# A change to a kernel

A Trainium2 kernel in Tile. Each change is traced through the code before it is run; then its result is given, and at the end why.

## The inputs

From the reference program:

~~~python
kernel_name = 'mk_gnn_preln_d1_gnn_r16_14283c'
_drawn_inputs = setup_inputs
def setup_inputs(seed: int=0):
    np.random.seed(seed)
    _w = jnp.asarray
    def _rec_inputs():
        import jax
        import jax.numpy as jnp
        _gk = jax.random.key(seed)
        x = -0.000202 + 1 * jax.random.normal(jax.random.fold_in(_gk, 1), (6250, 128), jnp.float32)
        src = jax.random.randint(jax.random.fold_in(_gk, 2), (200000,), 0, 6250, jnp.int32)
        dst = jnp.minimum((6250 * jax.random.uniform(jax.random.fold_in(_gk, 3), (200000,)) ** 2.0).astype(jnp.int32), 99999)
        _o = jnp.argsort(dst, stable=True)
        src = src[_o]
        dst = dst[_o]
        return (x, src, dst)
    x, src, dst = _rec_inputs()
    def _L0_gnn_setup():
        import jax, jax.numpy as jnp
        import numpy as np
        N = 3125
        E = 50000
        DIN = 128
        H = 256
        DOUT = 128
        NEG_SLOPE = 0.01
        def _lin(key, din, dout):
            return jax.random.normal(key, (din, dout), jnp.float32) * (1.0 / np.sqrt(din))
        def _sage_conv(x, src, dst, Wl, bl, Wr):
            agg = jax.ops.segment_max(x[src], dst, num_segments=x.shape[0])
            agg = jnp.where(jnp.isfinite(agg), agg, 0.0)
            return agg @ Wl + bl + x @ Wr
        key = jax.random.key(seed)
        ks = jax.random.split(key, 10)
        return {'x': jax.random.normal(ks[0], (N, DIN), jnp.float32), 'edge_index': jax.random.randint(ks[1], (2, E), 0, N, dtype=jnp.int64), 'Wl1': _lin(ks[2], DIN, H), 'bl1': jnp.zeros((H,), jnp.float32), 'Wr1': _lin(ks[3], DIN, H), 'Wl2': _lin(ks[4], H, H), 'bl2': jnp.zeros((H,), jnp.float32), 'Wr2': _lin(ks[5], H, H), 'Wl3': _lin(ks[6], H, DOUT), 'bl3': jnp.zeros((DOUT,), jnp.float32), 'Wr3': _lin(ks[7], H, DOUT)}
    _L0_gnn_all = _L0_gnn_setup()
    _L0_gnn_in = {k: v for k, v in _L0_gnn_all.items() if k in ('Wl1', 'bl1', 'Wr1', 'Wl2', 'bl2', 'Wr2', 'Wl3', 'bl3', 'Wr3')}
    del _L0_gnn_all
    return {'x': x, 'src': src, 'dst': dst, 'L0_gnn_Wl1': _L0_gnn_in['Wl1'], 'L0_gnn_bl1': _L0_gnn_in['bl1'], 'L0_gnn_Wr1': _L0_gnn_in['Wr1'], 'L0_gnn_Wl2': _L0_gnn_in['Wl2'], 'L0_gnn_bl2': _L0_gnn_in['bl2'], 'L0_gnn_Wr2': _L0_gnn_in['Wr2'], 'L0_gnn_Wl3': _L0_gnn_in['Wl3'], 'L0_gnn_bl3': _L0_gnn_in['bl3'], 'L0_gnn_Wr3': _L0_gnn_in['Wr3']}
def setup_inputs(seed=0):
    import zlib
    import numpy as np
    out = dict(_drawn_inputs(seed))
    spreads = {'L0_gnn_bl1': (0.0, 0.27), 'L0_gnn_bl2': (0.0, 0.1), 'L0_gnn_bl3': (0.0, 0.285)}
    factors = {}
    for name, (base, spread) in spreads.items():
        noise = np.random.default_rng([zlib.crc32(name.encode()), seed]).standard_normal(out[name].shape)
        drawn = base * np.exp(spread * noise) if base else spread * noise
        out[name] = jnp.asarray(drawn.astype(out[name].dtype))
    for name, factor in factors.items():
        out[name] = (out[name] * factor).astype(out[name].dtype)
    return out
~~~

## The kernel

This version passes the check below. Parts that the changes do not touch are left out, as marked.

~~~python
import itertools
from contextlib import ExitStack
import concourse.bass as bass
import concourse.tile as tile
from concourse import mybir
from concourse._compat import with_exitstack
from concourse.masks import make_identity
F32 = mybir.dt.float32
F32R = mybir.dt.float32r
BF16 = mybir.dt.bfloat16
I32 = mybir.dt.int32
I16 = mybir.dt.int16
U8 = mybir.dt.uint8
AF = mybir.ActivationFunctionType
OP = mybir.AluOpType
AX = mybir.AxisListType
P = 128
BIG = 2.0**127
EPS = 1e-5
SLOPE = 0.01
# ... lines 21 to 28 stand in the diff
    (12, 10, 9, 8, 8, 7, 6, 6, 6, 5, 5, 4, 4, 4, 3, 3, 3, 2, 2, 1),
    (14, 13, 11, 9, 7, 6, 4, 3),
# ... lines 31 to 34 left out
FOLDS = ((14, 22), (16, 20), (22, 38), (32, 47), (16, 20))
NEAR, FIRST, HI = 20, 30, 11
LISTED = 0
NP = NEAR - LISTED
DEEP = (24, 24, 40, 48, 24)
XL = 4
LESS = {("n", 0): 24, ("n", 20): 40, ("n", 28): 32, ("w", 0): 48, ("w", 4): 32}
WINDOW = (48, 64)
HOT, HOTS, MORE = 1024, 6, 1
IDX, IDX3, PAIRS = 4, 2, 4
EARLY = 44
@with_exitstack
def kernel_body(ctx: ExitStack, tc: tile.TileContext, x, src, dst,
                    Wl1, bl1, Wr1, Wl2, bl2, Wr2, Wl3, bl3, Wr3, out):
    nc = tc.nc
    N, D = x.shape
    (E,) = src.shape
    H = Wl1.shape[1]
    assert D == P and H == 2 * P and Wl3.shape[1] == D
    NT = -(-N // R)
    NG = NT // 2
    TAIL = N - (NT - 1) * R
    assert NT == 50 and 2 * P <= 256
# ... lines 58 to 65 stand in the diff
    assert NT * P <= NONE < LEAF and LEAF + NT * P < PAST < 1 << 15
    WIDE = list(range(VT, HI))
    NARROW = list(range(FIRST, NT)) + list(range(HI, FIRST))
    NW, NN = len(WIDE), len(NARROW)
    GROUPS = (
# ... lines 71 to 75 left out
    EXTRA = [("x", v) for v in range(NV)]
    PLANES = [units + (EXTRA if k == 1 else []) for k, units in enumerate(GROUPS)]
    NK, XK = len(GROUPS), len(GROUPS)
    LISTS = ([("n", i) for i in range(NEAR)],) + GROUPS[1:] + (EXTRA[XL:],)
# ... lines 80 to 83 left out
    NL = len(LISTS)
    assert all(len(CAPS[k]) == len(LISTS[k]) and CAPS[k][0] <= FOLDS[k][0] <= FOLDS[k][1] < DEEP[k] for k in range(NL))
    dram = ctx.enter_context(tc.tile_pool(name="dram", bufs=1, space=bass.MemoryType.DRAM))
    const = ctx.enter_context(tc.tile_pool(name="const", bufs=1))
    psum = ctx.enter_context(tc.tile_pool(name="psum", bufs=1, space=bass.MemoryType.PSUM))
    main = ExitStack()
    keep = main.enter_context(tc.tile_pool(name="keep", bufs=1))
# ... lines 91 to 93 left out
    edge = fields.enter_context(tc.tile_pool(name="edge", bufs=1, side="right"))
    tables = [dram.tile([NT * P + 1, f], F32, name=f"table{i}") for i, f in enumerate(widths)]
# ... lines 96 to 98 left out
    pairs = [None] + [
        [dram.tile([P, 2, 2, f], F32, name=f"pair{i}_{g}") for g in range(NG)]
# ... lines 101 to 103 left out
    best = {
# ... lines 105 to 107 left out
    joined = {f: dram.tile([NV * P + 1, f], F32, name=f"joined{f}") for f in (D, H)}
    cols = dram.tile([P, T], I16, name="cols")
    ODD = [sum(w == "w" for w, _ in units) for units in PLANES]
# ... lines 111 to 119 left out
    def planes(layer, k):
        return [u for u in PLANES[k] if not layer or u[0] != "x" or u[1] < XL]
# ... lines 122 to 128 stand in the diff
        return across0[a // XB][:, a % XB, :] if layer == 0 else across[layer][a, :, :]
    sched = ExitStack()
# ... lines 131 to 138 stand in the diff
        for p0, p1 in parts:
            q.dma_start(t_sb[p0:p1, :], a[p0 * T : p1 * T].rearrange("(p t) -> p t", t=T))
    lanes(nc.scalar, srci, src, ((96, 112), (112, FULL)))
    nc.scalar.dma_start(srci[FULL:, :REST], src[FULL * T :].rearrange("(o t) -> o t", o=1))
    lanes(nc.sync, srci, src, ((0, 96),))
    iota_f = const.tile([P, P], F32, name="iota_f")
    nc.gpsimd.iota(iota_f, pattern=[[1, P]], base=0, channel_multiplier=0,
                   allow_small_or_imprecise_dtypes=True)
    part_f = const.tile([P, 1], F32, name="part_f")
    nc.gpsimd.iota(part_f, pattern=[[0, 1]], base=0, channel_multiplier=1,
                   allow_small_or_imprecise_dtypes=True)
# ... lines 150 to 159 left out
    ident = const.tile([P, P], F32, name="ident")
# ... lines 161 to 169 left out
    floor = const.tile([1, H], F32, name="floor")
    nc.vector.memset(floor, -BIG)
    zeros = const.tile([1, H], F32, name="zeros")
# ... lines 173 to 180 left out
    before = const.tile([P, P], F32, name="before")
    nc.vector.tensor_scalar(before, iota_f, part_f, None, op0=OP.is_gt)
    def load_x(b):
        a0, b1 = b * XB, min((b + 1) * XB, NT - 1)
        if b1 < (b + 1) * XB:
            nc.sync.dma_start(xs[b][:TAIL, XB - 1, :], x[(NT - 1) * R :, :])
        v = x[a0 * R : b1 * R, :].rearrange("(a b) d -> b a d", b=R)
        for p0, p1 in ((0, 96), (96, 112), (112, R)):
            nc.sync.dma_start(xs[b][p0:p1, : b1 - a0, :], v[p0:p1, :, :])
# ... lines 190 to 213 stand in the diff
    nc.tensor.matmul(below_p[:, 0, :], ones, hist, start=True, stop=True)
    nc.tensor.matmul(below_p[:, 1, :], before, hist, start=True, stop=True)
    tot_s = first.tile([P, NT], F32, name="tot_s")
    nc.vector.tensor_copy(tot_s, below_p[:, 0, :])
    win_f = first.tile([P, NT], F32, name="win_f")
# ... lines 219 to 239 left out
    nc.vector.tensor_scalar(used, part_f, float(R), None, op0=OP.is_lt)
# ... lines 241 to 251 left out
    def ln_stats(b):
        st = first.tile([P, XB, 6], F32, tag="st", name="st", bufs=2)
        mv[b] = first.tile([P, XB, 2], F32, tag="mv", name="mv", bufs=2)
        for i in range(XB):
            nc.vector.bn_stats(st[:R, i, :], xs[b][:R, i, :])
        for i in range(XB):
            nc.vector.bn_aggr(mv[b][:R, i, :], st[:R, i, :])
    def ln_root(b):
        rstd[b] = first.tile([P, XB], F32, tag="rstd", name="rstd", bufs=2)
        nc.scalar.activation(rstd[b][:R, :], mv[b][:R, :, 1], AF.Sqrt, bias=eps[:R, :], scale=1.0)
    def ln_factors(b):
        nc.vector.reciprocal(rstd[b][:R, :], rstd[b][:R, :])
        nm[b] = first.tile([P, XB], F32, tag="nm", name="nm", bufs=2)
        nc.vector.scalar_tensor_tensor(
            nm[b][:R, :], mv[b][:R, :, 0], -1.0, rstd[b][:R, :], op0=OP.mult, op1=OP.mult
        )
    def ln_rows(b):
        ln_factors(b)
        for i in range(XB):
            nc.vector.tensor_scalar(
                hs[b % 2][:R, i, :], xs[b][:R, i, :], rstd[b][:R, i : i + 1], nm[b][:R, i : i + 1],
                op0=OP.mult, op1=OP.add,
            )
# ... lines 275 to 277 left out
        prs[b] = pr = first.tile([P, XB // 2, 2, 2, D], F32R, tag="pr0", name="pr0", bufs=2)
        nc.scalar.copy(pr[:, :, :, 0, :], h.rearrange("p (i s) d -> p i s d", s=2))
    def ln_relu(b):
        nc.scalar.activation(hs[b % 2][:R], hs[b % 2][:R], AF.Relu)
        ln_keep(b)
    def ln_rows_relu(b):
        for i in range(XB):
            nc.scalar.activation(
                hs[b % 2][:R, i, :], xs[b][:R, i, :], AF.Relu, bias=nm[b][:R, i : i + 1], scale=rstd[b][:R, i : i + 1]
            )
        ln_keep(b)
    def ln_halves(b):
        pr = prs[b]
        nc.vector.tensor_sub(
            pr[:, :, :, 1, :], hs[b % 2].rearrange("p (i s) d -> p i s d", s=2), pr[:, :, :, 0, :].bitcast(F32)
        )
        nc.sync.dma_start(pairs0[b], pr.bitcast(F32))
    def ln_turn(b):
        h, hT = hs[b % 2], hTb[b % 2]
        for i in range(0, XB, 4):
            m = min(4, XB - i)
            p = psum.tile([P, 4, P], F32, tag="t", bufs=2, name="h0T_p")
            for c in range(m):
                nc.tensor.transpose(p[:, c, :], h[:, i + c, :], ident)
            nc.scalar.copy(hT[:, i : i + m, :R], p[:, :m, :R])
        nc.sync.dma_start(across0[b], hT)
# ... lines 304 to 319 left out
    def places(c0, c1):
        cs = slice(c0, c1)
        nc.vector.tensor_scalar(at_n[:, cs], sums_w[:, cs], 0.5, WIN / 2.0, op0=OP.mult, op1=OP.add)
        nc.vector.scalar_tensor_tensor(at_n[:, cs], win_f[:, cs], float(WIN), at_n[:, cs], op0=OP.mult, op1=OP.add)
        next_p = psum.tile([P, NT], F32, tag="t", bufs=2, name="next_p")
        nc.tensor.matmul(next_p[:, cs], next_m, at_n[:, cs], start=True, stop=True)
        nc.vector.tensor_copy(at_i[:, cs], at_n[:, cs])
        nc.vector.tensor_sub(count_n[:, cs], next_p[:, cs], at_n[:, cs])
        nc.vector.tensor_scalar(count_n[:, cs], count_n[:, cs], 0.0, None, op0=OP.max)
# ... lines 329 to 333 left out
    def row(u):
        w, i = u
        if w == "n":
            n = WINDOW[i >= NEAR]
            o, at = rows_n[:, i, :n], at_i[:, NARROW[i] : NARROW[i] + 1]
        elif i < NW:
            o, at = rows_w[:, i, :], at_i[:, WIDE[i] : WIDE[i] + 1]
        else:
            o, at = rows_w[:, i, :CUT], pos_i[:, i - NW : i - NW + 1]
        nc.gpsimd.indirect_dma_start(
            out=o, out_offset=None, in_=singly, in_offset=bass.IndirectOffsetOnAxis(ap=at, axis=0)
        )
    over = keep.tile([P, 9], F32, name="over")
    bad = keep.tile([P, 2], F32, name="bad")
    def sorted_check():
        shift = first.tile([P, P], F32, name="shift")
        nc.vector.tensor_scalar(shift, iota_f, part_f, 1.0, op0=OP.subtract, op1=OP.is_equal)
        ends_n = first.tile([P, 2], F32, name="ends_n")
        nc.vector.tensor_scalar(ends_n[:, 0:1], dsti[:, T - 1 :], 1.0, None, op0=OP.add)
        nc.vector.tensor_scalar(ends_n[:, 1:2], dsti[:, 0:1], 1.0, None, op0=OP.add)
        last_p = psum.tile([P, 1], F32, tag="t", bufs=2, name="last_p")
        nc.tensor.matmul(last_p, shift, ends_n[:, 0:1], start=True, stop=True)
        falls = first.tile([P, T], F32, tag="c_i", name="falls")
        nc.vector.tensor_tensor(falls[:, 1:], dsti[:, 1:], dsti[:, : T - 1], op=OP.is_lt)
        nc.vector.reduce_sum(bad[:, 1:2], falls[:, 1:], axis=AX.X)
        nc.vector.tensor_tensor(bad[:, 0:1], ends_n[:, 1:2], last_p, op=OP.is_lt)
# ... lines 360 to 372 left out
        nc.tensor.matmul(v_p, before, nrow, start=True, stop=False)
        nc.tensor.matmul(v_p, ones, pre, start=False, stop=True)
        iota_r = first.tile([P, NV * P], F32, tag="xs0", name="iota_r")
# ... lines 376 to 392 left out
        nc.vector.tensor_scalar(each, each, float(CUT), None, op0=OP.min)
# ... lines 394 to 401 left out
            under = first.tile([P, NV * P], F32, tag="xs1", name="under")
# ... lines 403 to 446 left out
    def load_b(b, name, pool):
        t = pool.tile([1, b.shape[0]], F32, name=name)
        nc.sync.dma_start(t, b.rearrange("(o f) -> o f", o=1))
        return t
    wr, wl, bias, bias3 = [], [], [], []
    def load_layer(i, keep_in, pool):
        wr.append(load_w((Wr1, Wr2, Wr3)[i], f"wr{i + 1}", keep_in))
        wl.append(load_w((Wl1, Wl2, Wl3)[i], f"wl{i + 1}", keep_in))
    def split_bias(i, keep_in, pool):
        b = bias[i]
        FO = b.shape[1]
        rest = pool.tile([1, H], F32, tag="rest", name="rest")
        b3 = pool.tile([1, 3, H], BF16, tag="b_parts", name="b_parts", bufs=3)
        nc.vector.tensor_copy(b3[:, 0, :FO], b)
        nc.vector.tensor_sub(rest[:, :FO], b, b3[:, 0, :FO])
        nc.vector.tensor_copy(b3[:, 1, :FO], rest[:, :FO])
        nc.vector.tensor_sub(b3[:, 2, :FO], rest[:, :FO], b3[:, 1, :FO])
        t = keep_in.tile([3, FO], BF16, name=f"bias3_{i}")
# ... lines 465 to 472 stand in the diff
    def more_consts():
        nc.vector.tensor_sub(offd, ones, ident)
        nc.vector.tensor_copy(ident_b, ident)
        nc.vector.tensor_scalar(upto, iota_f, part_f, None, op0=OP.is_ge)
    more_consts()
    turn_w = iter(ORDER)
# ... lines 479 to 547 stand in the diff
            c2, c4 = FOLDS[k]
            most = [
# ... lines 550 to 556 stand in the diff
    def bc(ap, shape):
        return ap.to_broadcast(shape)
    def rows_of(us):
        w, i = us[0]
        assert [u for u in us] == [(w, i + j) for j in range(len(us))]
# ... lines 562 to 580 left out
    def mask_rows(us, S):
        n, W = len(us), width_of(us)
        r = rows_of(us)
        past = S(0, I16, n, W)
        nc.vector.tensor_tensor(
            past, iota_f[:, None, :W].to_broadcast([P, n, W]), count_of(us)[:, :, None].to_broadcast([P, n, W]),
            op=OP.is_ge,
        )
        nc.vector.scalar_tensor_tensor(r[:, :, :W], past, float(PAST), r[:, :, :W], op0=OP.mult, op1=OP.max)
    def flag_rows(us, S):
# ... lines 591 to 597 stand in the diff
            nc.vector.tensor_scalar(ri, r[:, :, :J], float(NONE), None, op0=OP.min)
            nc.vector.tensor_scalar(g, ri, 8, None, op0=OP.arith_shift_right)
            nc.vector.tensor_tensor(b, one[:, None, :].to_broadcast([P, n, J]), g, op=OP.logical_shift_left)
# ... lines 601 to 632 left out
        n, W, most = len(us), width_of(us), DEEP[k]
# ... lines 634 to 653 left out
        nc.vector.reduce_sum(left, there, axis=AX.X)
# ... lines 655 to 659 left out
    def rank_rows(k, S, pool):
# ... lines 661 to 679 left out
        at = pool.tile([P, len(LISTS[0])], F32, tag="rank_f", name="rank_f")
        nc.vector.reduce_sum(at[:, :n], run.rearrange("p v n -> p n v"), axis=AX.X)
        at_r = pool.tile([P, len(LISTS[0])], I32, tag="rank_i", name="rank_i")
        nc.vector.tensor_scalar(at_r[:, :n], at[:, :n], -1.0, None, op0=OP.add)
        lo = pool.tile([P, len(LISTS[0])], I32, tag="rank_lo", name="rank_lo")
# ... lines 685 to 690 stand in the diff
        i = 0
        while i < n:
            w, j = LISTS[k][i]
            us = [(w, j)]
            while i + len(us) < n and LISTS[k][i + len(us)] == (w, j + len(us)) and not (w == "w" and j + len(us) == NW):
                us.append((w, j + len(us)))
            if w != "x" and not (w == "w" and j >= NW):
                nc.vector.tensor_scalar(has[:, : len(us)], count_of(us), 0.0, None, op0=OP.is_le)
                nc.vector.tensor_add(at[:, i : i + len(us)], at[:, i : i + len(us)], has[:, : len(us)])
            i += len(us)
        nc.vector.tensor_scalar(end_i[k], at[:, :n], float(n * P), None, op0=OP.add)
# ... lines 702 to 735 stand in the diff
        n = len(us)
        r = rows_of(us)
        t = S(0, I16, BATCH * n, J).rearrange("p (i u) j -> p i u j", i=BATCH)
        for i in range(BATCH):
            nc.vector.tensor_scalar(
                t[:, i, :, :], r[:, :, :J], ((g0 + i) << 8) | (s << 7), None, op0=OP.bitwise_xor
            )
        w = J
        while w % 4 == 0 and w > 8:
            w //= 2
            nc.vector.tensor_tensor(t[:, :, :, :w], t[:, :, :, :w], t[:, :, :, w : 2 * w], op=OP.min)
        nc.vector.tensor_reduce(
            least.rearrange("p u g -> p g u")[:, g0 : g0 + BATCH, :], t[:, :, :, :w], op=OP.min, axis=AX.X
        )
    stored = [0] * len(GROUPS)
    def lookups(us, least, s, pool, tags=("v", "v8")):
        n = len(us)
        wide = us[0][0] == "w"
# ... lines 754 to 759 left out
        while i < n:
# ... lines 761 to 768 left out
            nc.scalar.copy(part.rearrange("g (c k) -> g c k", k=P), p[:, :m, :])
            at = PLANES[k].index(us[i]) + (ODD[k] if s or us[i][0] != "w" else 0)
            nc.sync.dma_start(idx[k][:, at * P : (at + m) * P], part)
            stored[k] += m * P
# ... lines 773 to 783 stand in the diff
        return (v if dt == F32 else v.bitcast(dt)).rearrange("p (a b) -> p a b", b=b)
    def S_first(i, dt, a, b):
        return view(scratch[i], dt, a, b)
    near = keep.tile([P, 2], F32, name="near")
    nc.vector.scalar_tensor_tensor(near[:, 0:1], part_f, 1.0, used, op0=OP.add, op1=OP.mult)
    for q in range(1, -1, -1):
        nc.vector.tensor_scalar(near[:, q : q + 1], near[:, 0:1], -1.0, -float(q * P), op0=OP.mult, op1=OP.add)
# ... lines 791 to 825 stand in the diff
        hT_p = psum.tile([P, K, P], F32, tag="t", bufs=2, name="hT_p")
        for k in range(K):
            nc.tensor.transpose(hT_p[:, k, :], h[:, k * P : (k + 1) * P], ident)
        hT = hTs[a % len(hTs)]
        nc.scalar.copy(hT[:, :K, :R], hT_p[:, :, :R])
# ... lines 831 to 836 left out
    def keep_halves(layer, a, h, pr):
        if pr is None:
            return
        F = widths[layer]
# ... lines 841 to 878 left out
    def load_pair(layer, sweep, g):
        F = widths[layer]
        at = pair_of(layer, g)
# ... lines 882 to 896 left out
    hots, gone, slots, turn_o = {}, {}, {}, [0]
# ... lines 898 to 905 left out
        t, of = idx_q[layer, k, g], 0
        tag = hot_tag()
        pool, n = (work, HOTS) if tag == "hot" else (later, MORE)
        hot = pool.tile([P, HOT], F32R, tag=tag, name="hot", bufs=n)
# ... lines 910 to 938 left out
    def products(step, s, p):
        layer, k, g, (_, w, c, odd_u) = step
        alone = odd_u is not None
        pr = pair_q[layer, sweep_of[layer, k], g][s]
        K = widths[layer] // P
        c0, pw = next(q for q in parts_of(layer, k) if q[0] <= c < q[0] + q[1] // P)
        hot = hots[layer, k, g, c0, s]
# ... lines 946 to 958 left out
    def maxima(step, s, p, acc):
        layer, k, g, (c, w, _, odd_u) = step
        if widths[layer] // P == 2:
            of, to = p[:, :, :w], acc[:, :, c * P : c * P + w]
        else:
            of, to = p.rearrange("p h c -> p (h c)")[:, :w], acc[:, 0, c * P : c * P + w]
# ... lines 965 to 968 left out
    maxed = []
    SYNC = mybir.DependencyInfo(mybir.DependencyClass.Sync, mybir.DependencyReason.DATA)
    class Listed:
        def __init__(self, layer, k):
# ... lines 973 to 975 left out
            self.to = best[self.F, k]
            self.seq = [(q, j) for q, m in enumerate(CAPS[k]) for j in range(-sum(fold_n[k]) if q == 0 else 0, m)]
            self.n = 4
            self.tiles, self.lets = {}, {}
        def group(self, q, j):
# ... lines 981 to 988 stand in the diff
                return
            assert here_now[0] >= listed_at[self.k]
            self.lets[key] = let = ring.tile([P, 4], I32, tag="let", name="let", bufs=14)
            nc.scalar.activation(let[:, : of.shape[1]], of, AF.Identity, scale=1.0)
# ... lines 993 to 997 left out
        def gather(self, t):
            q, j = self.seq[t]
            b, i = self.block(q, j)
            if i == 0:
                self.tiles[q, b, j < 0] = ring.tile([P, self.B, self.F], F32, tag="g", name="g", bufs=RING)
            _, key, at, final = self.group(q, j)
            let = self.lets.pop(key) if at == self.n - 1 or final else self.lets[key]
            got = nc.gpsimd.indirect_dma_start(
# ... lines 1006 to 1013 stand in the diff
                nc.vector.tensor_max(g[:h, :n, :], g[:h, :n, :], g[:h, w - n : w, :])
                w -= n
        def folded(self, parts, m):
            g, h = self.tiles[0, parts, True], P // parts
# ... lines 1018 to 1028 left out
        def maximum(self, t):
            q, j = self.seq[t]
            if j < 0:
                parts, i = self.block(q, j)
# ... lines 1033 to 1052 left out
    class Node:
# ... lines 1054 to 1077 left out
        def merge(self):
            K = self.K
# ... lines 1080 to 1118 left out
    class Joined:
# ... lines 1120 to 1138 left out
        def merge(self, v):
            K = self.K
# ... lines 1141 to 1149 left out
        def send(self, v):
            K, F = self.K, self.F
            p = psum.tile([P, K, P], F32, tag="t", bufs=2, name="jT_p")
            for i in range(K):
                nc.tensor.transpose(p[:, i, :], self.acc[:, i, v * P : (v + 1) * P], ident)
            t = node.tile([P, H], F32, tag="joined_v", name="joined_v", bufs=1)
            nc.scalar.copy(t[:, :F], p.rearrange("p k f -> p (k f)"))
            nc.sync.dma_start(joined[F][v * P : (v + 1) * P, :], t[:, :F])
    steps, begins, ends_at = [], [], {}
    SWEEPS = {0: ((0,), (1,), (2,), (3,)), 1: ((0, 1), (2,), (3,)), 2: ((0, 1), (2,), (3,))}
    sweep_of = {(layer, k): i for layer in range(3) for i, ks in enumerate(SWEEPS[layer]) for k in ks}
    for layer in range(3):
# ... lines 1162 to 1181 left out
    def plan(t, rank, f):
        agenda.setdefault((t, rank), []).append(f)
    LET, FRESH, TURN, MAXIMA, REST, LINEAR, MERGE, SOONER, GATHER, FETCH = range(10)
    LEAD = 2
    accs = {}
    def S_acc(i, dt, a, b):
        return view(acc_t[i // 2][:, 1, i % 2 * 12 * P :], dt, a, b)
# ... lines 1189 to 1200 stand in the diff
        for part in [list(p) for _, p in itertools.groupby(us, key=lambda u: u[0])]:
            chores.append((2.0, lambda part=part: mask_rows(part, S_acc)))
            chores.append((len(part) * (1.6 if part[0][0] == "w" else .5), lambda part=part: flag_rows(part, S_acc)))
            for i in range(0, len(part), 4):
                chores.append((len(part[i : i + 4]) * DEEP[k] / 18, lambda k=k, i0=i0 + i, p=part[i : i + 4]: pick_rows(k, i0, p, S_acc)))
# ... lines 1206 to 1210 left out
    def late_lookups(us, s):
        got = {}
        for g0 in range(0, NG, BATCH):
            def part(g0=g0):
                if g0 == 0:
                    got[0] = made.tile([P, len(us), NG], I16, tag="least", name="least", bufs=2)
# ... lines 1217 to 1219 left out
    parts_at = [0]
# ... lines 1221 to 1228 left out
    cuts = -(-len(LISTS[2]) // 8)
# ... lines 1230 to 1239 left out
    def spread(n0, n1, t0, t1):
        total, done = sum(c for c, _ in chores[n0:n1]), 0.0
        for n in range(n0, n1):
            c, f = chores[n]
            t = t0 + int((t1 - t0) * done / total)
            plan(t, MAXIMA, f)
            chore_us[t] = chore_us.get(t, 0.0) + c
# ... lines 1247 to 1257 stand in the diff
        end = begins[layer + 1]
# ... lines 1259 to 1264 left out
        layer, k, g, (_, w, _, odd_u) = steps[t]
# ... lines 1266 to 1275 left out
    for t in range(len(steps)):
        clock.append(clock[-1] + step_us(t))
    def room(t):
        us = clock[t + 1] - clock[t]
        return max(us - 1.25 * node_n.get(t, 0), 0.3 * us)
# ... lines 1281 to 1287 stand in the diff
    for layer in range(3):
        b0, end = begins[layer], begins[layer + 1]
        lists_ = [early_list if (layer, k) == (0, 0) else Listed(layer, k) if layer or k < NK else None for k in range(NL)]
        early = 0 if layer else EARLY
        turn = ends_at[layer, 2] - DELAY[layer]
        whens = []
        t0, t1 = max(b0 + 2, rows_at), end - 1 - SOON
        alone = len(SWEEPS[layer][-1]) == 1
        items = [(k, t) for k in ((0, 1, XK, 2, 3) if layer else range(NK)) for t in range(len(lists_[k].seq))]
        alone = alone and layer > 0
        if alone:
# ... lines 1299 to 1303 left out
            items = items[:mid] + own[:cut] + [q for q in items if q[0] == 2] + own[cut:]
            parted = len(items) - (len(own) - cut)
        for part, t0, t1 in (((items[:parted], t0, turn), (items[parted:], turn, t1)) if alone else ((items, t0, t1),)):
# ... lines 1307 to 1312 left out
            for i in range(n):
                while total[t + 1] <= total[-1] * i / n:
                    t += 1
                whens.append(t0 + t)
        done_at, at, now = [0] * NL, 0, BEHIND_US
        for i, (k, t) in enumerate(items):
# ... lines 1319 to 1325 stand in the diff
                    now = over_at = now + POOL_US
                at = max(at, min(step_at(over_at + LAND_US) + 1, t1 + SOON))
            if whens[i] is not None:
                plan(max(whens[i] - LEAD, 0), LET, lambda li=li, t=t: li.release(t))
                plan(whens[i], GATHER, lambda li=li, t=t: li.gather(t))
                if layer:
                    at = max(at, whens[i] + (SOON if k == NK - 1 and not (alone and i < parted) else DELAY[layer]))
# ... lines 1333 to 1341 left out
        def stages(ta, key, make, after=(3, 4, 5, 6)):
# ... lines 1343 to 1346 left out
            ):
                plan(ta + d, rank, lambda stage=stage: getattr(accs[key], stage)())
        for k in range(NK):
            t0 = max(ends_at[layer, k], done_at[k] + gap, done_at[XK] + gap if k == 1 else 0) + 1
            if k == 1:
# ... lines 1352 to 1358 stand in the diff
                    plan(t0 + 4 + 2 * v, MERGE, lambda key=key, v=v: accs[key].merge(v))
                for i in range(widths[layer] // P):
                    plan(t0 + 19 + i, MERGE, lambda key=key, i=i: accs[key].scan(i))
                for v in range(NV):
# ... lines 1363 to 1372 left out
            t0 = max(t0, late + 1)
# ... lines 1374 to 1380 left out
    for layer, k, g, _ in steps:
# ... lines 1382 to 1386 left out
    for i, (layer, k, g, (_, w, c, _)) in enumerate(steps):
        at_step.setdefault((layer, k, g, c), i)
    jobs_h = []
    for i, (layer, sweep, g) in enumerate(order):
# ... lines 1391 to 1396 left out
    def load_until(i):
        def tiles(j):
            ks = SWEEPS[order[j][0]][order[j][1]]
            return len([k for k in ks if k < NK - 1]), len([k for k in ks if k == NK - 1])
        while loaded[0] < len(order):
            used = [sum(x) for x in zip(*(tiles(j) for j in range(i, loaded[0] + 1)))]
            if used[0] > IDX or used[1] > IDX3:
                return
            layer, sweep, g = order[loaded[0]]
            for k in SWEEPS[layer][sweep]:
                load_idx(layer, k, g)
            loaded[0] += 1
# ... lines 1409 to 1414 left out
    def make_hots(t, most):
        while jobs_h and most and jobs_h[0][0] <= t + LOOK and hot_free(t):
            most -= 1
            _, i, job = jobs_h.pop(0)
# ... lines 1419 to 1429 stand in the diff
    made = making.enter_context(tc.tile_pool(name="made", bufs=1, side="right"))
    acc_t = [work.tile([P, 2, n * P], F32, name=f"acc{i}") for i, n in enumerate((NP + len(GROUPS[3]), NV + len(GROUPS[2])))]
    ACC = ((0, 0), (1, 0), (1, NV), (0, NP))
    def cut_off(i):
# ... lines 1434 to 1439 stand in the diff
        here = None
# ... lines 1441 to 1449 left out
        if t < len(steps):
            st = steps[t]
            layer, k, g, _ = st
            if (layer, k) not in accs:
                i, o = ACC[k]
                accs[layer, k] = acc_t[i][:, : widths[layer] // P, o * P : (o + len(GROUPS[k])) * P]
            here = (st,)
        def act(*ranks):
            for r in ranks:
# ... lines 1459 to 1465 stand in the diff
            products(before_[0], 0, p)
            both, alone = sides(before_[0][2]) == 2, before_[0][3][3] is not None
            if alone:
# ... lines 1469 to 1475 stand in the diff
                products(before_[0], 1, p)
# ... lines 1477 to 1487 left out
    nc.vector.reduce_sum(falls_s, falls_p, axis=AX.X)
# ... lines 1489 to 1495 left out
def general_path(tc, psum, dram, const, x, src, dst, wl, wr, biases, ones, ident, iota_f, part_f, upto, out):
    nc = tc.nc
    N, D = x.shape
    (E,) = src.shape
    H = wl[0].shape[2]
    NA = -(-N // P)
    FULL = E // T
    REST = E - FULL * T
    with tc.tile_pool(name="all", bufs=1) as edges, tc.tile_pool(name="each", bufs=2) as work:
        bias = []
# ... lines 1506 to 1524 left out
        nc.vector.tensor_scalar(below, iota_f, part_f, None, op0=OP.is_lt)
# ... lines 1526 to 1603 left out
        nc.vector.reduce_sum(run, tmp, axis=AX.X)
# ... lines 1605 to 1625 left out
        tables = [dram.tile([NA * P, f], F32, name=f"g_table{i}") for i, f in enumerate((D, H, H))]
# ... lines 1627 to 1649 left out
        for layer in range(3):
            F = tables[layer].shape[1]
            K, FO = wl[layer].shape[1:]
# ... lines 1653 to 1744 left out
    got = tuple(r.results[0][f"out_{i}_dram"] for i in range(len(_OUTS)))
    return got[0]
~~~

## The check

Each version is built for the chip and then run in the instruction-level simulator with its race detector on. The run must end, and the outputs must be finite and agree with the reference within bounds. A version can fail by a data race, a semaphore race, a deadlock, NaN or inf, wrong values, a read of memory that it has not written, or a refusal by the build. The simulator fills memory that was never written with NaN and refuses most reads of bytes that still belong to an earlier tile. Tile gives a tile its slot at its first write; tiles of one tag take their slots in the order in which the code first writes them, while other ready work may be reordered; a deadlock over slots is found when the kernel is built.

## Change 1, to the kernel above

~~~diff
--- before.py
+++ after.py
@@ -21,8 +21,8 @@
 R = 127
 T = 1573
 CUT = 64
-CB = 40
-WIN = 400
+CB, CN = 40, 32
+WIN, WINS = 200, 8
 LEAF = 1 << 14
 VT, NV = 3, 8
 CAPS = (
@@ -58,8 +58,8 @@
     FULL = E // T
     REST = E - FULL * T
     assert FULL == P - 1 and 0 < REST and E + P <= P * T
-    assert E % (4 * WIN) == 0
-    NS = E // (4 * WIN)
+    assert E % (WINS * WIN) == 0
+    NS = E // (WINS * WIN)
     widths = (D, H, H)
     NONE = NG << 8
     PAST = 125 << 8
@@ -122,7 +122,10 @@
     FW = [len(planes(1, k)) * P if k else DW[k] for k in range(len(GROUPS))]
     OW = [n * P for n in ODD]
     far = [dram.tile([P, NG, FW[k]], U8, name=f"far{k}") for k in range(len(GROUPS))]
-    picks = [dram.tile([len(LISTS[k]) * P, DEEP[k]], I16, name=f"picks{k}") for k in range(NL)]
+    RAGGED = []
+    for k in range(NL):
+        ms = [FOLDS[k][1], *CAPS[k][1:]]
+        RAGGED.append([(sum(ms[:q]), m) for q, m in enumerate(ms)])
     def pair_of(layer, g):
         return pairs0[2 * g // XB][:, g % (XB // 2)] if layer == 0 else pairs[layer][g]
     def across_of(layer, a):
@@ -131,8 +134,8 @@
     sched.enter_context(tc.manual_schedule())
     setup = ExitStack()
     first = setup.enter_context(tc.tile_pool(name="first", bufs=1))
-    samples = first.tile([NS, 4], I32, name="samples")
-    nc.sync.dma_start(samples, dst.rearrange("(p k w) -> p k w", k=4, w=WIN)[:, :, 0])
+    samples = first.tile([NS, WINS], I32, name="samples")
+    nc.sync.dma_start(samples, dst.rearrange("(p k w) -> p k w", k=WINS, w=WIN)[:, :, 0])
     srci = first.tile([P, T], I32, tag="ends", name="srci")
     nc.vector.memset(srci[96:, REST:], 0)
     def lanes(q, t_sb, a, parts):
@@ -190,24 +193,24 @@
     BLOCKS = list(range(NT // XB - 1, -1, -1))
     for b in BLOCKS:
         load_x(b)
-    s_t = first.tile([NS, 4], I32, name="s_t")
+    s_t = first.tile([NS, WINS], I32, name="s_t")
     nc.vector.tensor_scalar(s_t, samples, 129, 64, op0=OP.mult, op1=OP.add)
     nc.vector.tensor_scalar(s_t, s_t, 14, None, op0=OP.arith_shift_right)
-    s_c = first.tile([NS, 4], F32, name="s_c")
+    s_c = first.tile([NS, WINS], F32, name="s_c")
     nc.vector.tensor_copy(s_c, s_t)
-    s_r = first.tile([NS, 4], F32, name="s_r")
+    s_r = first.tile([NS, WINS], F32, name="s_r")
     nc.vector.scalar_tensor_tensor(s_r, s_c, -float(R), samples, op0=OP.mult, op1=OP.add)
-    is_r = first.tile([NS, 4, P], BF16, name="is_r")
+    is_r = first.tile([NS, WINS, P], BF16, name="is_r")
     nc.vector.tensor_tensor(
-        is_r, iota_f[:NS, None, :].to_broadcast([NS, 4, P]), s_r[:, :, None].to_broadcast([NS, 4, P]), op=OP.is_equal
+        is_r, iota_f[:NS, None, :].to_broadcast([NS, WINS, P]), s_r[:, :, None].to_broadcast([NS, WINS, P]), op=OP.is_equal
     )
-    is_c = first.tile([NS, 4, NT], BF16, name="is_c")
+    is_c = first.tile([NS, WINS, NT], BF16, name="is_c")
     nc.vector.tensor_tensor(
-        is_c, iota_f[:NS, None, :NT].to_broadcast([NS, 4, NT]), s_c[:, :, None].to_broadcast([NS, 4, NT]), op=OP.is_equal
+        is_c, iota_f[:NS, None, :NT].to_broadcast([NS, WINS, NT]), s_c[:, :, None].to_broadcast([NS, WINS, NT]), op=OP.is_equal
     )
     hist_p = psum.tile([P, NT], F32, tag="t", bufs=2, name="hist_p")
-    for k in range(4):
-        nc.tensor.matmul(hist_p, is_r[:, k, :], is_c[:, k, :], start=(k == 0), stop=(k == 3))
+    for k in range(WINS):
+        nc.tensor.matmul(hist_p, is_r[:, k, :], is_c[:, k, :], start=(k == 0), stop=(k == WINS - 1))
     hist = first.tile([P, NT], F32, name="hist")
     nc.vector.tensor_copy(hist, hist_p)
     below_p = psum.tile([P, 2, NT], F32, tag="t", bufs=2, name="below_p")
@@ -465,8 +468,8 @@
         for k in range(3):
             nc.sync.dma_start(t[k : k + 1, :], b3[:, k, :FO])
         bias3.append(t)
-    ORDER = list(range(FIRST, NT)) + list(range(VT)) + list(range(VT, FIRST))[::-1]
-    AHEAD = NEAR + VT
+    HALF = FIRST + NP // 2
+    ORDER = list(range(FIRST, HALF)) + list(range(VT)) + list(range(HALF, NT)) + list(range(VT, FIRST))[::-1]
     offd = const.tile([P, P], F32, name="offd")
     ident_b = const.tile([P, P], BF16, name="ident_b")
     upto = const.tile([P, P], F32, name="upto")
@@ -479,69 +482,23 @@
     def some(n):
         for c in itertools.islice(turn_w, n):
             window(c)
-    ln_stats(4)
-    ln_stats(3)
-    some(9)
-    ln_root(4)
-    ln_rows(4)
-    some(4)
-    ln_root(3)
-    ln_stats(2)
-    ln_rows(3)
-    some(3)
-    ln_relu(4)
-    some(3)
-    ln_root(2)
-    some(1)
-    ln_turn(4)
-    some(3)
-    places(FIRST, NT)
-    places(0, VT)
-    for i in range(NEAR):
-        row(("n", i))
-    ln_relu(3)
-    ln_halves(4)
-    ln_turn(3)
-    ln_rows(2)
-    ln_stats(1)
-    ln_halves(3)
-    ln_relu(2)
-    ln_turn(2)
-    ln_root(1)
-    ln_factors(1)
-    ln_stats(0)
-    ln_rows_relu(1)
-    ln_halves(2)
-    ln_root(0)
-    ln_factors(0)
-    ln_turn(1)
-    ln_halves(1)
-    ln_rows_relu(0)
-    sorted_check()
-    ln_turn(0)
-    ln_halves(0)
-    some(NT - AHEAD)
-    load_layer(0, const, first)
-    for i, b in enumerate((bl1, bl2, bl3)):
-        bias.append(load_b(b, f"b{i + 1}", first))
-    for layer in range(3):
-        nc.sync.dma_start(tables[layer][0:1, :], floor[:, : widths[layer]])
-    for (f, k), s in best.items():
-        n = len(LISTS[k]) * P
-        nc.sync.dma_start(s[n : n + 1, :], floor[:, :f])
-        nc.sync.dma_start(s[n + 1 :, :], zeros[:, :f])
-    for f, s in joined.items():
-        nc.sync.dma_start(s[NV * P :, :], zeros[:, :f])
-    ell = [keep.tile([P, len(LISTS[k]), DEEP[k]], I16, name=f"ell{k}") for k in range(NL)]
+    ell = [keep.tile([P, sum(RAGGED[k][-1])], F32, name=f"ell{k}") for k in range(NL)]
     fold_n = [(-(-(c2 - CAPS[k][0]) // 2), -(-(c4 - c2) // 4)) for k, (c2, c4) in enumerate(FOLDS)]
-    fold = [keep.tile([P, sum(fold_n[k])], I16, name=f"fold{k}") for k in range(NL)]
+    fold = [keep.tile([P, sum(fold_n[k])], F32, name=f"fold{k}") for k in range(NL)]
+    moved = {0: ident}
+    for d in (32, 64, 96):
+        moved[d] = const.tile([P, P], F32, name=f"moved{d}")
     end_i = [keep.tile([P, len(LISTS[k])], I32, name=f"end_i{k}") for k in range(NL)]
     picked = [edge.tile([P, len(LISTS[k]), DEEP[k]], I16, name=f"picked{k}") for k in range(NL)]
     to_i = [edge.tile([P, len(LISTS[k])], I32, name=f"to_i{k}") for k in range(NL)]
+    lane_f = edge.tile([P, len(LISTS[0])], F32, name="lane_f")
+    block_f = edge.tile([P, len(LISTS[0])], F32, name="block_f")
     left_n = [edge.tile([P, len(LISTS[k])], F32, name=f"left_n{k}") for k in range(NL)]
     down = [const.tile([P, DEEP[k] + 1], F32, name=f"down{k}") for k in range(NL)]
     lim = [const.tile([P, DEEP[k]], F32, name=f"lim{k}") for k in range(NL)]
     def list_consts():
+        for d in (32, 64, 96):
+            nc.vector.tensor_scalar(moved[d], iota_f, part_f, float(d), op0=OP.subtract, op1=OP.is_equal)
         for k in range(NL):
             m = DEEP[k]
             nc.vector.tensor_scalar(down[k], iota_f[:, : m + 1], -1.0, float(m), op0=OP.mult, op1=OP.add)
@@ -550,7 +507,6 @@
                 P * sum(c >= v for c in CAPS[k]) if v <= CAPS[k][0] else P // 2 if v <= c2 else P // 4 if v <= c4 else 0
                 for v in range(m, 0, -1)
             ]
-            nc.vector.memset(fold[k], 0)
             for n, g in itertools.groupby(range(m), key=lambda i: most[i]):
                 g = list(g)
                 nc.vector.memset(lim[k][:, g[0] : g[-1] + 1], float(n))
@@ -591,7 +547,7 @@
         n, W = len(us), width_of(us)
         r = rows_of(us)
         wide = us[0][0] == "w"
-        J = CUT if wide else CB
+        J = CUT if wide else CB if us[0][1] >= NEAR else CN
         b = S(3, I32, n, J)
         if wide:
             ri, g, o, seen = (S(i, I32, n, J) for i in (0, 1, 2, 1))
@@ -685,6 +641,8 @@
         nc.vector.tensor_scalar(lo[:, :n], at_r[:, :n], P - 1, None, op0=OP.bitwise_and)
         nc.vector.tensor_scalar(at_r[:, :n], at_r[:, :n], 7, None, op0=OP.arith_shift_right)
         nc.vector.scalar_tensor_tensor(to_i[k], lo[:, :n], float(n), at_r[:, :n], op0=OP.mult, op1=OP.add)
+        nc.vector.tensor_copy(lane_f[:, :n], lo[:, :n])
+        nc.vector.tensor_copy(block_f[:, :n], at_r[:, :n])
         has = pool.tile([P, len(LISTS[0])], F32, tag="rank_h", name="rank_h")
         nc.vector.tensor_scalar(has[:, :n], left_n[k], 0.0, None, op0=OP.is_gt)
         nc.vector.scalar_tensor_tensor(at[:, :n], to_i[k], -float(n * P), has[:, :n], op0=OP.add, op1=OP.mult)
@@ -702,34 +660,51 @@
         nc.vector.tensor_tensor(sums[:, 0, : V - 1], p[:, 1, : V - 1], lim[k], op=OP.is_gt)
         o = k if k < NK else 4 + k
         nc.vector.reduce_sum(over[:, o : o + 1], sums[:, 0, : V - 1], axis=AX.X)
-    sent = {k: [] for k in range(NL)}
-    gap_t = const.tile([P, 1], F32, name="gap_t")
-    def send_row(k, i):
-        nc.gpsimd.memset(gap_t, 0.0)
-        s = nc.gpsimd.indirect_dma_start(
-            out=picks[k], out_offset=bass.IndirectOffsetOnAxis(ap=to_i[k][:, i : i + 1], axis=0),
-            in_=picked[k][:, i, :], in_offset=None,
+    def parts_of_list(k, most):
+        n, width_k = len(LISTS[k]), sum(RAGGED[k][-1])
+        m = min(n, most // max(P, width_k))
+        m = -(-n // -(-n // m))
+        return [range(i, min(i + m, n)) for i in range(0, n, m)]
+    def place(k, us, S, at):
+        n, W = len(us), sum(RAGGED[k][-1])
+        of = slice(us[0], us[-1] + 1)
+        hot, data = S(at[0], F32, n, P), S(at[1], F32, n, W)
+        nc.vector.tensor_tensor(
+            hot, iota_f[:, None, :].to_broadcast([P, n, P]), lane_f[:, of, None].to_broadcast([P, n, P]), op=OP.is_equal
         )
-        for j in sent[k]:
-            tc.declare_no_dep(s.ins, j.ins, reason="rows are disjoint")
-        sent[k].append(s)
-    def load_ell(k):
-        n = len(LISTS[k])
-        rows = picks[k].rearrange("(p q) m -> p q m", q=n)
-        nc.sync.dma_start(ell[k], rows)
+        for q, (o, m) in enumerate(RAGGED[k]):
+            nc.vector.scalar_tensor_tensor(
+                data[:, :, o : o + m], block_f[:, of, None].to_broadcast([P, n, m]), float(q), picked[k][:, of, :m],
+                op0=OP.is_equal, op1=OP.mult,
+            )
+        return hot, data
+    def gather_rows(k, us, hot, data):
+        W = sum(RAGGED[k][-1])
+        p = psum.tile([P, 512], F32, tag="t", bufs=2, name="ell_p")
+        for i in range(len(us)):
+            nc.tensor.matmul(p[:, :W], hot[:, i, :], data[:, i, :], start=(i == 0), stop=(i == len(us) - 1))
+        if us[0] == 0:
+            nc.scalar.copy(ell[k], p[:, :W])
+        else:
+            nc.vector.tensor_add(ell[k], ell[k], p[:, :W])
+    def fold_rows(k):
+        p = psum.tile([P, sum(fold_n[k])], F32, tag="t", bufs=2, name="fold_p")
         to, c0 = 0, CAPS[k][0]
         for parts, m, c1 in ((2, fold_n[k][0], FOLDS[k][0]), (4, fold_n[k][1], FOLDS[k][1])):
             h = P // parts
-            for i in range(parts):
-                a, b = c0 + i * m, min(c0 + (i + 1) * m, c1)
-                if a < b:
-                    nc.sync.dma_start(fold[k][i * h : (i + 1) * h, to : to + b - a], rows[:h, 0, a:b])
+            cuts = [(i * h, c0 + i * m, min(c0 + (i + 1) * m, c1)) for i in range(parts)]
+            cuts = [(d, a, b) for d, a, b in cuts if a < b]
+            for j, (d, a, b) in enumerate(cuts):
+                nc.tensor.matmul(
+                    p[:, to : to + b - a], moved[d][:h, :], ell[k][:h, a:b], start=(j == 0), stop=(j == len(cuts) - 1)
+                )
             to, c0 = to + m, c1
+        nc.scalar.copy(fold[k], p)
     def window_check():
         for i, (c0, c1, n) in enumerate(
             ((FIRST, NT, WINDOW[0]), (HI, FIRST, WINDOW[1]), (VT, HI, 2 * CUT))
         ):
-            t = first.tile([P, NT], F32, name="past_window")
+            t = made.tile([P, NT], F32, name="past_window")
             nc.vector.tensor_scalar(t[:, : c1 - c0], count_n[:, c0:c1], float(n), None, op0=OP.is_gt)
             nc.vector.reduce_sum(over[:, 5 + i : 6 + i], t[:, : c1 - c0], axis=AX.X)
     def expand(us, J, g0, s, least, S):
@@ -773,11 +748,7 @@
             i += m
     BATCH = 5
     assert NG % BATCH == 0
-    sizes = (2400, 1200, 1200, 1200)
-    scratch = [
-        first.tile([P, n], F32, tag=tag, name=f"scratch{i}", bufs=1 + (i == 0))
-        for i, (n, tag) in enumerate(zip(sizes, ("pr0", "hs0", "hs1", "hTb0")))
-    ]
+    scratch = [first.tile([P, n], F32, name=f"scratch{i}") for i, n in enumerate((1000, 400, 400, 400))]
     def view(flat, dt, a, b):
         n = a * b // (2 if dt == I16 else 1)
         v = flat[:, :n]
@@ -791,35 +762,87 @@
     beyond = keep.tile([P, 1], F32, name="beyond")
     nc.vector.tensor_scalar(beyond, near[:, 1:2], -1.0, None, op0=OP.mult)
     L0 = LISTS[0]
+    half = NP // 2
     list_consts()
-    half = NP // 2
+    for i, b in enumerate((bl1, bl2, bl3)):
+        bias.append(load_b(b, f"b{i + 1}", first))
+    ln_stats(4)
+    ln_stats(3)
+    some(6)
+    ln_root(4)
+    some(1)
+    ln_root(3)
+    some(6)
+    ln_rows(4)
+    places(FIRST, HALF)
+    for i in range(half):
+        row(("n", i))
+    places(0, VT)
+    some(5)
+    ln_relu(4)
+    ln_rows(3)
+    ln_stats(2)
+    some(5)
+    ln_turn(4)
+    ln_root(2)
+    ln_halves(4)
+    ln_relu(3)
+    ln_rows(2)
+    ln_stats(1)
+    ln_root(1)
     mask_rows(L0[:half], S_first)
     flag_rows(L0[:half], S_first)
+    places(HALF, NT)
+    for i in range(half, NEAR):
+        row(("n", i))
+    some(6)
+    ln_turn(3)
+    ln_halves(3)
     pick_rows(0, 0, L0[:half], S_first)
-    places(VT, FIRST)
+    some(4)
+    ln_relu(2)
+    ln_factors(1)
+    ln_stats(0)
+    ln_root(0)
+    some(6)
+    ln_turn(2)
+    ln_rows_relu(1)
+    ln_halves(2)
+    ln_factors(0)
+    some(6)
+    ln_turn(1)
+    ln_rows_relu(0)
     mask_rows(L0[half:NP], S_first)
     flag_rows(L0[half:NP], S_first)
+    ln_halves(1)
+    pick_rows(0, half, L0[half:NP], S_first)
+    some(NT)
+    ln_turn(0)
+    least = first.tile([P, NP, NG], I16, name="least_a")
+    for g0 in range(0, NG, BATCH):
+        expand(L0[:half], CN, g0, 0, least[:, :half, :], S_first)
+    for g0 in range(0, NG, BATCH):
+        expand(L0[half:NP], CN, g0, 0, least[:, half:, :], S_first)
+    lookups(L0[:NP], least, 0, first, ("hs0", "hs1"))
+    ln_halves(0)
+    places(VT, FIRST)
     for i in range(NEAR, NN):
         row(("n", i))
-    for i in range(NW):
-        row(("w", i))
-    pick_rows(0, half, L0[half:NP], S_first)
-    rank_rows(0, S_first, first)
-    for i in range(len(L0)):
-        send_row(0, i)
-    load_ell(0)
+    load_layer(0, const, first)
+    for i in range(3):
+        split_bias(i, const, first)
+    for layer in range(3):
+        nc.sync.dma_start(tables[layer][0:1, :], floor[:, : widths[layer]])
+    for (f, k), s in best.items():
+        n = len(LISTS[k]) * P
+        nc.sync.dma_start(s[n : n + 1, :], floor[:, :f])
+        nc.sync.dma_start(s[n + 1 :, :], zeros[:, :f])
+    for f, s in joined.items():
+        nc.sync.dma_start(s[NV * P :, :], zeros[:, :f])
     rows_v = virtual()
     next(rows_v)
-    least = first.tile([P, NP, NG], I16, name="least_a")
-    for g0 in range(0, NG, BATCH):
-        if g0 == 2 * BATCH:
-            next(rows_v, None)
-            for v in range(NV):
-                row(("w", NW + v))
-        expand(L0[:NP], CB, g0, 0, least, S_first)
-    lookups(L0[:NP], least, 0, first, ("xs0", "xs1"))
-    for i in range(3):
-        split_bias(i, const, first)
+    next(rows_v, None)
+    sorted_check()
     def halves(layer, a, h):
         F = widths[layer]
         K = F // P
@@ -981,8 +1004,8 @@
             if j < 0:
                 i, m = j + sum(fold_n[self.k]), sum(fold_n[self.k])
                 return fold[self.k][:, i : min(i + self.n, m)], (q, True, i // self.n), i % self.n, i == m - 1
-            m = CAPS[self.k][q]
-            return ell[self.k][:, q, j : min(j + self.n, m)], (q, False, j // self.n), j % self.n, j == m - 1
+            m, o = CAPS[self.k][q], RAGGED[self.k][q][0]
+            return ell[self.k][:, o + j : o + min(j + self.n, m)], (q, False, j // self.n), j % self.n, j == m - 1
         def release(self, t):
             of, key, at, _ = self.group(*self.seq[t])
             if at:
@@ -1006,8 +1029,9 @@
                 out=self.tiles[q, b, j < 0][:, i, :], out_offset=None, in_=tables[self.layer],
                 in_offset=bass.IndirectOffsetOnAxis(ap=let[:, at : at + 1], axis=0),
             )
-            if maxed:
-                tc.add_manual_dep(got.ins, maxed[-1].ins.name, SYNC, reason="gathers keep to the steps")
+            behind = 1 if self.layer else 4
+            if len(maxed) >= behind:
+                tc.add_manual_dep(got.ins, maxed[-behind].ins.name, SYNC, reason="gathers keep to the steps")
         def halve(self, g, h, w):
             while w > 1:
                 n = w // 2
@@ -1189,12 +1213,17 @@
     chores = []
     here_now, listed_at = [0], {0: 0}
     sends_at = {}
-    def send(k):
-        for j in range(len(LISTS[k])):
-            send_row(k, j)
-    def load(k):
-        load_ell(k)
+    def known(k):
+        fold_rows(k)
         listed_at[k] = here_now[0]
+    def move(k, t):
+        for us in parts_of_list(k, 12 * P):
+            got = []
+            plan(t, MAXIMA, lambda us=us, got=got: got.extend(place(k, us, S_acc, (1, 3))))
+            plan(t + 1, MAXIMA, lambda us=us, got=got: gather_rows(k, us, *got))
+            t += 2
+        plan(t, MAXIMA, lambda: known(k))
+        return t
     def late_rows(k):
         us = LISTS[k]
         i0 = 0
@@ -1247,11 +1276,9 @@
             done += c
             if n in sends_at:
                 k = sends_at[n]
-                plan(t + 3, MAXIMA, lambda k=k: send(k))
-                plan(t + 9, MAXIMA, lambda k=k: load(k))
-                loaded_in[k] = t + 9
+                loaded_in[k] = move(k, t + 1)
     loaded_in = {}
-    for (n0, n1), (t0, t1) in zip(itertools.pairwise(parts_at), ((0, 54), (55, 108), (110, 172))):
+    for (n0, n1), (t0, t1) in zip(itertools.pairwise(parts_at), ((5, 54), (55, 108), (110, 172))):
         spread(n0, n1, t0, t1)
     node_n = {}
     for layer in range(3):
@@ -1281,7 +1308,7 @@
     def step_at(us):
         return max(t for t in range(begins[1]) if clock[t] <= max(us, 0.0))
     DELAY = (8, 6, 6)
-    POOL_US, LAND_US, BEHIND_US = 1.34, 12.0, 62.0
+    POOL_US, LAND_US, BEHIND_US = 1.26, 12.0, 75.0
     SOON = 4
     rows_at = 1
     early_list = Listed(0, 0)
@@ -1319,7 +1346,7 @@
             li = lists_[k]
             if layer == 0:
                 if whens[i] is None:
-                    over_at = 10 + 1.25 * i
+                    over_at = 24 + 1.25 * i
                 else:
                     now = max(now, clock[loaded_in[k] + 3] if k in loaded_in else now)
                     whens[i] = min(step_at(now), t1)
@@ -1352,7 +1379,7 @@
                 key = (layer, "joined")
                 def start(key=key, layer=layer):
                     accs[key] = Joined(layer, accs[layer, 1])
-                plan(t0, MAXIMA, start)
+                plan(t0, LET, start)
                 for v in range(NV):
                     plan(t0 + 2 * v, FETCH, lambda key=key, v=v: accs[key].fetch(v))
                     plan(t0 + 3 + 2 * v, MAXIMA, lambda key=key, v=v: accs[key].join(v))
@@ -1419,11 +1446,6 @@
             load_until(i)
             one_hot(*job)
     LOOK = 6
-    soon = early_list
-    for t in range(EARLY):
-        soon.release(t)
-        soon.gather(t)
-    window_check()
     setup.close()
     work = main.enter_context(tc.tile_pool(name="work", bufs=1))
     making = ExitStack()
@@ -1434,6 +1456,22 @@
         nc.vector.memset(acc_t[0][:, i, (NP - 1) * P + KEPT : NP * P], -BIG)
     cut_off(0)
     pair_until(0)
+    load_until(0)
+    halves_of = list(zip(parts_of_list(0, 12 * P), ((1, 3), (0, 2)), strict=True))
+    rank_rows(0, S_acc, made)
+    placed = [place(0, us, S_acc, at) for us, at in halves_of]
+    for (us, _), got in zip(halves_of, placed):
+        gather_rows(0, us, *got)
+    fold_rows(0)
+    for t in range(EARLY):
+        early_list.release(t)
+        early_list.gather(t)
+        if t == 5:
+            for v in range(NV):
+                row(("w", NW + v))
+    for i in range(NW):
+        row(("w", i))
+    window_check()
     before_ = None
     open_later = []
     for t in range(max(max(agenda)[0] + 1, len(steps) + 1)):
@@ -1459,7 +1497,7 @@
                 for f in agenda.get((t, r), ()):
                     f()
         put_off_until(t)
-        act(LET, FRESH, TURN)
+        act(LET, FETCH, FRESH, TURN)
         make_hots(t, 1 if t else HOTS)
         if before_:
             p = psum.tile([P, 2, 512], F32, tag="pg", name="pg", bufs=3)
@@ -1469,7 +1507,7 @@
                 maxima(before_[0], 0, p, accs[before_[0][:2]])
             if alone and both:
                 p = psum.tile([P, 2, 512], F32, tag="pg", name="pg", bufs=3)
-        act(MAXIMA, REST, LINEAR, MERGE, SOONER, GATHER, FETCH)
+        act(MAXIMA, REST, LINEAR, MERGE, SOONER, GATHER)
         make_hots(t, HOTS + MORE)
         if before_:
             if both:
~~~

### Trace

1. The hunks in order.
- Constants: `CB, CN = 40, 32`, `WIN, WINS = 200, 8`. The asserts and `NS` follow them.
- DRAM `picks` goes. `RAGGED` offsets come in.
- `samples`, `s_t`, `s_c`, `s_r`, `is_r`, `is_c` widen from 4 to `WINS`. The histogram loop runs 8 matmuls.
- `ORDER` is split at `HALF`.
- The old setup sequence is removed. `ell` and `fold` become F32. `moved`, `lane_f`, `block_f` are new. The memset of `fold` goes.
- `flag_rows` takes `J = CN` for near rows. `rank_rows` also writes `lane_f` and `block_f`.
- `send_row` and `load_ell` become `place`, `gather_rows`, `fold_rows` (PSUM tag `t`). `window_check` allocates from `made`.
- `scratch` gets its own slots of 1000/400/400/400.
- The setup is reordered, and `lookups` takes the tags `hs0`, `hs1`.
- `Listed.group` indexes `RAGGED`. Gathers of layer 0 lag by 4. `move` replaces send and load, and the timings shift.
- After `setup.close()`: rank, place, gather, fold, early gathers, wide rows, `window_check`. `FETCH` moves ahead in `act`.

2. Samples. E = 200000 and WINS*WIN = 1600, so NS = 125, as with 4*400. `rearrange("(p k w) -> p k w", k=8, w=200)[:, :, 0]` gives [125, 8]. The matmuls run k = 0 (start), 1..6, 7 (stop), one group in `hist_p`. The counts sum to 1000, small integers. `places` uses `WIN / 2.0` and `float(WIN)`, which follow the new spacing. Closed for the printed part; the body of `window` is left out.

3. `ORDER`. NP = 20, HALF = 40. The list is 30..39, 0..2, 40..49, then 29 down to 3: 10+3+10+27 = 50. The `some` counts before `places(FIRST, HALF)` are 6+1+6 = 13, covering 30..39 and 0..2. Then 5+5 = 10 cover 40..49 before `places(HALF, NT)`. Then 6+4+6+6 and `some(NT)` exhaust the rest before `places(VT, FIRST)`. Closed.

4. `RAGGED`. The 20-entry CAPS row gives ms = 22, 10, 9, ..., 1, with sum 22+96 = 118. `sum(RAGGED[k][-1])` is last offset plus last width, 118. `p[:, :118]` lies in one 2 KiB bank. `parts_of_list(0, 1536)`: 1536 // 128 = 12, two parts, m = 10, ranges 0..9 and 10..19, matching the strict zip of two pairs.

5. Is the matmul scatter right? `hot[p, i, f]` is one where f equals the row's lane. `data` holds picks only in the row's block q. The product lands each row's picks at partition lane, offset o of block q, and every other entry is 0, the floor row. `ell[k]` is wholly written by `scalar.copy` when `us[0] == 0`, then added to; in `tensor_add` only one input is PSUM. Closed.

6. Is `fold` wholly written without its memset? For CAPS 12 and FOLDS (14, 22): fold_n = (1, 2). Region one: cuts (0,12,13) and (64,13,14). Region two: d = 0, 32, 64, 96 with a = 14, 16, 18, 20. `moved[d][:h, :]` is [h, 128], so the j = 0 matmul writes all 128 partitions. The second region's start clears the bank's bits, but, as the Trainium skill says in "PSUM — Partial Sum Buffer", not the data, and region one is finished by then. Both operands start at partition 0. Closed.

7. Scratch sizes. `expand` on 10 units with J = 32: 5*10*32 I16 = 800 words against 1000. `flag_rows` b: 10*32 = 320 against 400. `mask_rows`: 10*48 I16 = 240. All fit. The body of `pick_rows` is left out.

8. `place` writes areas 1 and 3 of the accumulators in one step, and `gather_rows` reads them in the next. Can a chore overwrite them in between? `expand` uses `S(0, ...)`; `flag_rows` uses 3. Which chores follow a rank is in left-out lines. Open, not claimed.

9. Wide rows after `setup.close()`. `row` reads `at_i` and `pos_i`, now after pool `first` has closed. Where these two are allocated is left out. `count_n` is read late by the chores already. Open.

10. The tags of `lookups`. The call is `lookups(L0[:NP], least, 0, first, ("hs0", "hs1"))`, and `ln_halves(0)` stands after it. `ln_halves` reads `hs[b % 2].rearrange(...)`, for b = 0 that is `hs[0]`. The old scratch list took tags `pr0`, `hs0`, `hs1`, `hTb0` in the same pool, with `bufs=1 + (i == 0)`: two for `pr0` (whose tile prints `bufs=2`) and one for the others. So `hs0` points to a one-slot tag held by the LayerNorm tile `hs[0]`. Last trip: `ln_rows_relu(0)` writes `hs[0]`, `ln_turn(0)` reads it, `lookups` asks for a new `hs0` tile, and `ln_halves(0)` reads `hs[0]` once more.

11. Can that order resolve? The old order ended every use of `hs` (`ln_turn(0)`, `ln_halves(0)`) before the scratch tiles took the tags, and its `lookups` used `xs0`, `xs1`, free by then. Now the first write of the `hs0` tile in `lookups` needs the release of `hs[0]`, and the release comes after `nc.vector.tensor_sub(pr[...], hs[0]...)`. That subtraction is later in the code, inside `tc.manual_schedule()`. If the first write is on VectorE, as the cast of I16 `least` would be, it stands before the subtraction on one in-order queue: the write waits for the release and the release waits for the subtraction behind it. The allocating lines of `lookups` and of `hs` are left out, so the engine and the tag of `hs` are read from the printed tags only.

12. Remaining. `split_bias` runs after `load_b`. `sorted_check` reads `dsti` inside `first`, before the close. `start` at `LET` precedes `FETCH` in `act(LET, FETCH, ...)`, so `accs[key]` exists. Those close.

13. Weighing. The scatter arithmetic, the folds and the sampling hold. Two places stay open on unseen lines (steps 8, 9). The slot cycle over `hs0` rests on printed call order and printed tags, and would be met first, when the kernel is built. The forecast is a deadlock over that slot, with doubt left by the omitted allocations.

Verdict before the run: it deadlocks (chance of passing: 36 in 100).

### Result

The version deadlocked.

~~~text
DeadlockException: Deadlock detected!
Tile v_1343 (needed by I-1344, InstTensorScalarPtr from kernel.py::730) is waiting for a slot of tag 'hs0' of pool 'first' (bufs=1); all of that tag's slots are held by hs0_290.
If the tiles on a line above must be live at the same time, raise bufs= for their tag or give some of them another tag.
  line 1780, in kernel: with _tile.TileContext(nc) as tc:
~~~

## Trying a fix

Steps 10 and 11 found this fault: `v_1343`, the tile that I-1344 writes in `lookups`, wants the single `hs0` slot of pool `first`, and `hs0_290` is the LayerNorm tile still due in `ln_halves(0)`. That last reader must come before `lookups`; the tags can stay.

~~~diff
--- before.py
+++ after.py
@@ -824,6 +824,6 @@
     for g0 in range(0, NG, BATCH):
         expand(L0[half:NP], CN, g0, 0, least[:, half:, :], S_first)
+    ln_halves(0)
     lookups(L0[:NP], least, 0, first, ("hs0", "hs1"))
-    ln_halves(0)
     places(VT, FIRST)
     for i in range(NEAR, NN):
~~~

With `ln_halves(0)` first, every printed use of both `hs` tiles precedes `lookups`, so the `hs0` and `hs1` slots can be released. The subtraction needs only `hs[0]` and `prs[0]`, both written by `ln_rows_relu(0)`, and no tile or byte is added. The risk is a second fault behind the build stop: the accumulator areas used by `place` (step 8) or the late wide rows (step 9). Passing is more likely than not. Chance of passing: 70 in 100.

The patched version deadlocked.

~~~text
DeadlockException: Deadlock detected!
Tile starts_1578 (needed by I-1579, InstTensorScalarPtr from kernel.py::418) is waiting for a slot of tag 'ends' of pool 'first' (bufs=1); all of that tag's slots are held by dsti_275.
If the tiles on a line above must be live at the same time, raise bufs= for their tag or give some of them another tag.
  line 1780, in kernel: with _tile.TileContext(nc) as tc:
~~~

### A second try, on top of the first

The first fault is gone: the message no longer names `hs0`, and another order fault that it hid now shows. I-1579 (`kernel.py::418`) is the first write of `starts_1578` and wants the single `ends` slot of pool `first`, held by `dsti_275`. Line 418 lies in a left-out part, likely in `virtual`. `sorted_check` reads `dsti` for `ends_n` and `falls`. In the kernel that passes it is called before `rows_v = virtual()`; change 1 put it after both `next(rows_v)` calls. So `starts` waits for the release of `dsti`, and that waits for Vector reads placed later in code and queue. Those reads have to come first. Moving the call keeps the shared slot; `bufs=2` would cost another slot. It goes after `some(NT)`, right before `rows_v = virtual()`.

~~~diff
--- before.py
+++ after.py
@@ -840,8 +840,8 @@
     for f, s in joined.items():
         nc.sync.dma_start(s[NV * P :, :], zeros[:, :f])
+    sorted_check()
     rows_v = virtual()
     next(rows_v)
     next(rows_v, None)
-    sorted_check()
     def halves(layer, a, h):
         F = widths[layer]
~~~

All printed readers of `dsti` then precede `virtual`, so its `ends` slot can be released before `starts` is written, in the order of the passing kernel. No tile and no byte is added. `falls` is released before `virtual` starts. The risk lies behind the build: another tag shared on left-out lines, `at_i` or `pos_i` read after `first` closes, or the accumulator areas of `place`. Two slot faults in one reordering leave doubt, yet passing stays likelier. Chance of passing: 72 in 100.

The patched version passed the check.

The run confirms that both moves together end the slot waits. As the second move crosses only `virtual()` and its two `next` calls, it bears out the try's guess that `starts` is written there. The patch cures the fault for the check and keeps the rest of change 1. It gives up the late places of `ln_halves(0)` and `sorted_check()`; other tags, or more slots for these two where SBUF has the room, were among the other remedies and were not run. The patched version was not run on a chip.

## Why change 1 failed

Two one-slot tags were each asked for too early. Tile gives a tile its slot at its first write, and the code stands under `tc.manual_schedule()`. So every use of the former holder of a one-slot tag that runs on the engine of the next holder's first write (here VectorE) must be traced before that write.

Before the change this held for both tags. The last `ln_halves(0)` came before the scratch tiles borrowed `hs0`, and `lookups` borrowed `xs0` and `xs1` instead. Likewise `sorted_check()` had made its reads of `dsti` before `virtual()` wrote into the slot that `dsti` had held.

The second fault follows the same rule by another road. No tag was renamed there: the last reader was moved behind a borrower that was already in place. Each of the two messages names one blocked tile, and this wait showed only once the first was gone.

On a chip. The build stops while the instructions are being ordered, so no program exists and nothing reaches a chip.

The trace in hindsight. The forecast was right: the build met a deadlock over the slot of `hs0`. Step 10 found the late reader of `hs[0]` and step 11 drew the cycle.

The counts hold when recounted: 13 and 10 windows, width 118, two parts of 10, `fold_n` (1, 2), 800, 320 and 240 words.

Step 11 guessed the first writer as a cast on VectorE; the message gives only `InstTensorScalarPtr`. It also inferred the tag of `hs`, which the message's `hs0_290` bears out.

Step 12 missed the second fault. It checked `sorted_check` against the closing of `first`, but not against the tag that `virtual()` borrows, so "Those close" does not hold for that call. The message of the first try places `dsti` in `first`, as the step assumed.

The code behind the doubts of steps 8 and 9 stands unchanged in the patched version, so for the check neither was a fault.

To carry over. When a reordering moves a reader, or makes a helper borrow the one-slot tag of an older tile under a manual schedule, list every call that still uses the older tile, and require those that run on the engine of the borrower's first write, or that depend on work behind it, to stand before that write, or give the borrower another tag or more slots. Do this for each tag: a report of one such wait can hide the next.
